# A change to a kernel

A Trainium2 kernel in raw Bass. Each change is traced through the code before it is run; then its result is given, and at the end why.

## The inputs

From the reference program:

~~~python
kernel_name = 'mk_gps_d1_gnn_r32_a7fd4b'
~~~

The reference program's inputs, by name, type and shape:

~~~text
x: float32 [10000, 512]
src: int32 [10000]
dst: int32 [10000]
L0_gnn_label: int32 [1]
L0_gnn_W1_l: float32 [512, 512]
L0_gnn_W1_r: float32 [512, 512]
L0_gnn_b1: float32 [512]
L0_gnn_W2_l: float32 [512, 512]
L0_gnn_W2_r: float32 [512, 512]
L0_gnn_b2: float32 [512]
L0_mix_w_qkv: float32 [512, 1536]
L0_mix_proj_mat: float32 [8, 64, 64]
L0_mix_w_proj: float32 [512, 512]
L0_mix_b_proj: float32 [512]
L0_ffn_Wr: float32 [512, 8]
L0_ffn_br: float32 [8]
L0_ffn_W1: float32 [8, 512, 64]
L0_ffn_b1: float32 [8, 64]
L0_ffn_W2: float32 [8, 64, 512]
L0_ffn_b2: float32 [8, 512]
~~~

## The kernel

This version passes the check below. Parts that the changes do not touch are left out, as marked.

~~~python
from contextlib import ExitStack
import concourse.bass as bass
from concourse import mybir
P = 128
D = 512
KC = D // P
TG = 4
GROUP = TG * P
N = 10000
NG = 4 * -(-N // (4 * GROUP))
NP = NG * GROUP
NT = NG * TG
PAIRS = NG // 2
TRASH = NP - P
HEADS, HD = 8, 64
EXP, EH = 8, 64
SLOTS = 21
AW = 520
LOW = 32
STACK = LOW + EXP
EPS = 1e-5
REG = NP + 2 * P
XT = (NP + EXP * (P - 1)) // P
CH = 13
RING = 5
CW = 1120
TB = 18
ALU = mybir.AluOpType
ACT = mybir.ActivationFunctionType
F32 = mybir.dt.float32
F32R = mybir.dt.float32r
I32 = mybir.dt.int32
U32 = mybir.dt.uint32
def need(eng, sem, value):
    if not (isinstance(value, int) and value <= 0):
        eng.wait_ge(sem, value)
def active(t, lag, count):
    return not isinstance(t, int) or 0 <= t - lag < count
def turns(eng, body, tail, head=1, last=0, skip=0):
    for k in range(skip, 8 * head):
        body(k // 8, k % 8)
    with eng.Fori(head, PAIRS - last) as it:
        for k in range(8):
            body(it, k)
    for k in range(8 * last):
        body(PAIRS - last + k // 8, k % 8)
    for k in range(tail):
        body(PAIRS, k)
def group_turns(eng, body, tail, head=1, last=0):
    for b in range(2 * head):
        body(b // 2, b % 2)
    with eng.Fori(head, PAIRS - last) as it:
        for b in range(2):
            body(it, b)
    for b in range(2 * last):
        body(PAIRS - last + b // 2, b % 2)
    for b in range(tail):
        body(PAIRS + b // 2, b % 2)
def group_steps(body, tail):
    for g in range(NG + tail):
        body(g)
def tile_steps(body, tail):
    for s in range(XT + tail):
        body(s)
def lagged(turn, k, lag, per=8):
    return turn + (k - lag) // per, (k - lag) % per
def build(nc, x, src, dst, w1lT, w1rT, b1, w2lT, w2rT, b2, wqT, wkT, wv, pmat, wproj, bproj,
          wr, br, f1, fb1, f2, fb2, ident_in, tri_in, bmask_in, hmask_in, trash_in, expand_in,
          consts_in, pad_in, out):
    with ExitStack() as ctx:
        def sb(name, shape, dt=F32):
            return ctx.enter_context(nc.sbuf_tensor(name, shape, dt))
        def sem(name):
            return ctx.enter_context(nc.semaphore(name))
        def split_d(name, shape):
            return [nc.dram_tensor(f"{name}_{n}_d", shape, F32) for n in ("high", "low")]
        w1l_d, w2r_d, f2_d = (split_d(w, [P, KC * D]) for w in ("w1l", "w2r", "f2"))
        hT_d = nc.dram_tensor("hT_d", [NG, P, KC * GROUP], F32)
        q_d = nc.dram_tensor("q_d", [NG, P, KC * GROUP], F32)
        r_d = nc.dram_tensor("r_d", [NG, P, KC * GROUP], F32)
        agg1_d = nc.dram_tensor("agg1_d", [NP, AW], F32)
        agg2_d = nc.dram_tensor("agg2_d", [NP, D], F32)
        y_d = nc.dram_tensor("y_d", [NP, D], F32)
        part_d = nc.dram_tensor("part_d", [NG, P, TG * D], F32)
        b2_d = nc.dram_tensor("b2_d", [2, EXP * D], F32)
        xs_d = nc.dram_tensor("xs_d", [EXP * REG, AW], F32)
        agg1_g = agg1_d.ap().rearrange("(g p j) w -> g p (j w)", p=P, j=TG)
        agg2_g = agg2_d.ap().rearrange("(g p j) w -> g p (j w)", p=P, j=TG)
        y_g = y_d.ap().rearrange("(g p j) w -> g p (j w)", p=P, j=TG)
        x_g = x.rearrange("(g p j) w -> g p (j w)", p=P, j=TG)
# ... lines 91 to 93 left out
        bank = [ctx.enter_context(nc.psum_tensor(f"bank{i}", [P, D], F32)) for i in range(8)]
# ... lines 95 to 101 left out
        KS = sb("KS", [P, KC, STACK])
        ksum = sb("ksum", [P, KC])
        rdeg = sb("rdeg", [P, NT])
        arena = sb("arena", [P, SLOTS, TG * D])
        base = nc.sbuf_base - SLOTS * TG * D * 4
        def at(name, first, count=1, dt=F32, shape=None):
            return nc.alloc_sbuf_tensor_at(name, shape or [P, count, TG, D], dt,
                                           offset=base + int(first * TG * D * 4))
        def halves(name, first, count=1):
            return [at(f"{name}_high", first, count, F32R), at(f"{name}_low", first + count, count, F32R)]
# ... lines 112 to 116 left out
        E = at("head_expand", 9.5, dt=F32R, shape=[P, KC, P])
# ... lines 118 to 123 left out
        bagg, baT = at("b_agg", 2, shape=[P, 2, TG, AW]), halves("aggT", 5)
        rin, by, bhT = at("r_in", 7, 2), at("b_y", 10, 2), halves("hT_made", 12)
        W1l, W2l = halves("W1l", 16), spare
        zero = at("zero", 19, shape=[P, TG * AW])
        W2r = halves("W2r", 0)
        mhT, hT = [at("hT_high", 16, 2, F32R), at("hT_low", 2, 2, F32R)], at("hT", 2, 2)
        mqz, mx_ = halves("qz", 5, 2), at("m_x", 10, 2)
        phq = [at("phi_q0", 18), at("phi_q1", 4)]
        W1x = at("W1x", 0, shape=[P, EXP * KC * EH + EH])
        W2a, W2b = at("W2_twice", 16, dt=F32R, shape=[P, EXP, D]), at("W2_low_b2", 19, dt=F32R, shape=[P, EXP, D])
        rp = [at(f"r_part{i}", s, shape=[P, TG, D]) for i, s in ((0, 18), (2, 11), (3, 14))]
        ra = [at(f"r_agg{i}", s, shape=[P, TG, D]) for i, s in enumerate((4, 2, 3, 15))]
        rows = at("r_rows", 5, shape=[P, RING, TG, AW])
        rxn, rxT = at("r_xn", 13, shape=[P, 2, D]), at("r_xnT", 13.5, shape=[P, 2, KC, P])
        b2raw, b2s = at("b2_raw", 13, shape=[P, D]), at("b2_halves", 13.25, dt=F32R, shape=[P, D])
        def word(name, first, shape, dt=F32):
            return nc.alloc_sbuf_tensor_at(name, [P] + shape, dt, offset=base + (12 * TG * D + first) * 4)
# ... lines 141 to 143 left out
        brc, lane, rev, first = word("br", 288, [1]), cst[:, 290:291], cst[:, 296:304], cst[:, 304:312]
        order, idn = cst[:, 824:824 + XT], cst[:, 1040:1040 + NT]
        before, allp = word("r_before", 1120, [P], F32R), word("r_all", 912, [P], F32R)
        eq, sc, onehot, pos = (word(f"r_{n}", 1280 + 32 * i, [TG, EXP], F32R if i == 2 else F32) for i, n in
                               enumerate(("equal", "score", "onehot", "place")))
        pad = at("x_pad", 10.125, shape=[P, AW])
# ... lines 150 to 168 left out
        G = sb("G", [P, 4, D])
        G_low = nc.alloc_sbuf_tensor_at("G_low", [P, 4, D], F32R, offset=nc.sbuf_base - 4 * D * 4)
        S = sb("S", [P, 4, P], F32R)
# ... lines 172 to 175 left out
        O = sb("O", [P, 4, AW])
# ... lines 177 to 183 left out
        rp, lgT = [rp[0], G, *rp[1:]], low
        rd = sb("rd", [P, 2, TG])
        pd = sb("pd", [P, D])
        acc, m0 = pd, low[:, 0, :]
        def pair(name):
            return [sem(f"{name}{b}") for b in range(2)]
# ... lines 190 to 203 left out
        e_mm, e_o, e_sc = sem("edge_summed"), sem("edge_sums_out"), sem("edge_scattered")
# ... lines 205 to 226 left out
        m_ph, m_ht, m_x, m_st = (pair(n) for n in ("mix_phi_in", "mix_hT_in", "mix_x_in", "mix_stored"))
# ... lines 228 to 230 left out
        m_p, m_po = sem("mix_product"), sem("mix_part")
        r_in = [sem(f"r_part_and_agg_in{k}") for k in range(4)]
        r_sc = [sem(f"r_scattered{k}") for k in range(RING)]
        r_x2 = sem("r_rdegree_x2_stats")
# ... lines 235 to 248 left out
        def prepared(eng):
            eng.drain().then_inc(s_prep, 1)
            eng.wait_ge(s_prep, 5)
        def need_apart(eng, sem, value):
            need(eng, sem, value)
            if not isinstance(value, int):
                eng.sem_inc(s_past[eng.engine], 1)
        def flat(buf, b=0):
            return buf[:, b].rearrange("p c n -> p (c n)").bitcast(F32)
        def chunks(psum):
            return psum[:, :].rearrange("p (c n) -> p c n", c=KC)
        def low_half(eng, out_, full, high):
            return eng.tensor_tensor(out_, full, high.bitcast(F32), ALU.subtract)
        def kpn(w):
            return w.rearrange("(c p) n -> p c n", p=P)
        LAG = ({"gather": 2, "stats": 4, "norm": 5, "build": 5, "high": 5, "sum": 6, "scatter": 7},
# ... lines 265 to 271 left out
        def edge_steps(turn, k):
            t = 8 * turn + k
            if isinstance(t, int) and t < 32:
                return mix_edges[t]
            return [lagged(turn, k, -ahead)] if active(t, -ahead, NT + 5) else []
        def item(ph, turn, k, what):
            lag = LAG[ph][what]
            t = 8 * turn + k
            if not active(t, lag, NT):
                return None
            turn_l, kk = lagged(turn, k, lag)
            return t - lag, turn_l, kk // 4, kk % 4
        def edge_load(sp, ph, turn, b):
            g = 2 * turn + b
            need(sp, e_s, ph * NT + 4 * g - 4)
            need(sp, e_gl, ph * NT + 4 * g - 4)
            for to, of in ((esrc[:, b, :], src_g[g]), (edst[:, b, :], dst_g[g]),
                           (erow[:, b, :], dst_row[g].to_broadcast([P, GROUP]))):
                sp.dma_start(to, of).then_inc(e_in[b], 16)
        def gather(pool, ph, i, turn, b, j, table):
            if j == 0:
                need_apart(pool, e_in[b], 48 * (ph * PAIRS + turn + 1))
            need_apart(pool, e_mm, ph * NT + i - 3)
            pool.indirect_dma_start(G[:, j, :], None, table,
                                    bass.IndirectOffsetOnAxis(ap=esrc[:, b, j:j + 1], axis=0)
                                    ).then_inc(e_g[j], 16)
        def edge_gather(pool, ph, turn, k, table, skip=0):
            it = item(ph, turn, k, "gather")
            if it and not (isinstance(it[0], int) and it[0] < skip):
                gather(pool, ph, *it, table)
        def edge_scatter(pool, ph, turn, k, agg, width):
            it = item(ph, turn, k, "scatter")
            if it:
                i, _, b, j = it
                if ph == 0 and isinstance(i, int) and i == 0:
                    pool.wait_ge(s_z1, 16 * NG)
                need_apart(pool, e_o, ph * NT + i + 1)
                need_apart(pool, e_sc, 16 * (ph * NT + i))
                pool.indirect_dma_start(agg, bass.IndirectOffsetOnAxis(ap=eidx[:, 4 * b + j, 0:1], axis=0),
                                        O[:, j, 0:width], None, compute_op=ALU.add).then_inc(e_sc, 16)
        def edge_build(dve, ph, turn, k):
# ... lines 313 to 317 left out
            if j == 0:
                dve.wait_ge(e_in[b], 48 * (ph * PAIRS + turn1 + 1))
                dve.tensor_copy(dstf[:, b, :], edst[:, b, :]).then_inc(e_f, 1)
                dve.wait_ge(e_f, 2 * ug + 1)
# ... lines 322 to 337 left out
        def edge_pe(pe, ph, turn, k, psum):
            it = item(ph, turn, k, "sum")
            if it:
                i, _, _, j = it
                pe.wait_ge(e_s, ph * NT + i + 1)
                need(pe, e_o, ph * NT + i)
                pe.wait_ge(e_gl, ph * NT + i + 1)
                pe.matmul(psum, S[:, j, :], G_high[:, j % 2, :], start=True, stop=False)
                pe.matmul(psum, S[:, j, :], G_low[:, j, :], start=False, stop=True).then_inc(e_mm, 1)
        def edge_out(act, ph, turn, k, psum):
            it = item(ph, turn, k, "sum")
            if it:
                i, _, _, j = it
                act.wait_ge(e_mm, ph * NT + i + 1)
                need(act, e_sc, 16 * (ph * NT + i - 3))
                act.copy(O[:, j, 0:D], psum).then_inc(e_o, 1)
        def edge_high(act, ph, turn, k):
            it = item(ph, turn, k, "high")
            if it:
                i, turn1, b, j = it
                if ph == 0:
                    act.wait_ge(e_n, i + 1)
                else:
                    act.wait_ge(e_g[j], 16 * (NT // 4 + 2 * turn1 + b + 1))
                need(act, e_mm, ph * NT + i - 1)
                act.copy(G_high[:, j % 2, :], G[:, j, :]).then_inc(e_gh, 1)
        def edge_low(pool, ph, turn, k):
            it = item(ph, turn, k, "high")
            if it:
                i, _, _, j = it
                pool.wait_ge(e_gh, ph * NT + i + 1)
                low_half(pool, G_low[:, j, :], G[:, j, :], G_high[:, j % 2, :]).then_inc(e_gl, 1)
# ... lines 370 to 372 left out
        def split_parts(i, q):
            return splits[i][1][0][:, 0, q, :], splits[i][1][1][:, 0, q, :], raw[:, 0, q, :]
# ... lines 375 to 381 left out
        def _(sp):
# ... lines 383 to 404 left out
            def nodes(turn, k):
# ... lines 406 to 421 left out
                if active(g, 0, NG) and j == 3:
                    sp.dma_start(agg2_g[g].rearrange("p (q w) -> p q w", w=D),
                                 zs[:, None, :].bitcast(F32).to_broadcast([P, TG, D])).then_inc(s_z2, 16)
                if isinstance(t, int) and t in split_end:
# ... lines 426 to 430 left out
                    if i + 1 < len(splits):
                        sp.dma_start(raw[:, 0], kpn(splits[i + 1][0])).then_inc(s_raw, 16)
                    else:
                        sp.dma_start(wvs[:, 0], kpn(wv)).then_inc(s_fw, 16)
                if isinstance(t, int) and t == NT - 2:
# ... lines 436 to 447 left out
            def hid_in(turn, b):
                g = 2 * turn + b
                sp.dma_start(flat(rin, b), r_d[g]).then_inc(b_rin[b], 16)
                sp.dma_start(bagg[:, b].rearrange("p j w -> p (j w)"), agg1_g[g]).then_inc(b_agg[b], 16)
# ... lines 452 to 474 left out
                if isinstance(g, int) and g == 2:
                    sp.wait_ge(c_ml, KC)
                    for n in range(2):
                        sp.dma_start(flat(W2r[n]), w2r_d[n][:]).then_inc(s_w1l, 16)
                if isinstance(g, int) and g == 3:
                    sp.dma_start(flat(phq[0]), q_d[0]).then_inc(m_ph[0], 16)
            group_turns(sp, hidden, 1, head=2, last=1)
            for b in range(2):
                sp.wait_ge(b_yst[b], 16 * PAIRS)
                sp.dma_start(flat(mx_, b), x_g[b]).then_inc(m_x[b], 16)
            sp.wait_ge(b_hst, 16 * NG)
            sp.wait_ge(b_yo, NT)
            for to, of in ((cst[:, :], consts_in),
                           (b2raw[0:EXP, :], fb2), (b2raw[LOW:STACK, :], fb2)):
                sp.dma_start(to, of).then_inc(s_craw, 16)
            def w2_in(to, twice, odd, of):
                sp.dma_start(to[HD * twice:HD * twice + HD, odd:EXP:2, :].bitcast(F32),
                             of.ap()[HD * odd:HD * odd + HD].rearrange("h (c n) -> h c n", c=KC)).then_inc(s_f, 16)
            def mix(turn, k):
                b, j = k // 4, k % 4
                g = 2 * turn + b
                known = isinstance(g, int)
                if active(g, 1, NG) and j == 0 and not (known and g < 3):
                    turn1, b1_ = lagged(turn, b, 1, 2)
                    sp.wait_ge(m_p, 4 * (g - 2))
                    sp.dma_start(flat(hT, b1_), hT_d[g - 1]).then_inc(m_ht[b1_], 16)
                if j == 1:
                    if active(g, 3, NG):
                        sp.wait_ge(m_po, 4 * (g - 2))
                        sp.dma_start(part_d[g - 3], flat(mx_, 1 - b)).then_inc(m_st[1 - b], 16)
                    if active(g, 1, NG) and not (known and g < 3):
                        turn1, b1_ = lagged(turn, b, 1, 2)
                        sp.wait_ge(m_st[b1_], 16 * turn1)
                        sp.dma_start(flat(mx_, b1_), x_g[g - 1]).then_inc(m_x[b1_], 16)
                if active(g, -1, NG) and j == 2 and not (known and g < 1):
                    turn1, b1_ = lagged(turn, b, -1, 2)
                    sp.wait_ge(m_qz, 4 * g)
                    sp.dma_start(flat(phq[b1_]), q_d[2 * turn1 + b1_]).then_inc(m_ph[b1_], 16)
                for turn_e, ke in edge_steps(turn, k):
                    if ke % 4 == 2:
                        turn1, b1_ = lagged(turn_e, ke // 4, -1, 2)
                        g1 = 2 * turn1 + b1_
                        if active(g1, 0, NG) and not (isinstance(g1, int) and g1 < 2):
                            edge_load(sp, 1, turn1, b1_)
                if known and g == 3 and j == 3:
                    sp.wait_ge(s_craw, 16 * 3)
                    for to, of in ((wrs[:, :, :], kpn(wr)), (brc[0:EXP, :], br),
                                   (b1s[:, :, :].rearrange("p e h -> p (e h)"), fb1.to_broadcast([P, EXP * EH]))):
                        sp.dma_start(to, of).then_inc(s_craw, 16)
                if known and g == 5 and j == 3:
                    sp.wait_ge(s_b2, 3)
                    for n in range(2):
                        sp.dma_start(b2_d.ap()[n:n + 1].rearrange("a (e n) -> (a e) n", e=EXP),
                                     b2s[LOW * n:LOW * n + EXP, :].bitcast(F32)).then_inc(s_craw, 16)
                if known and g == 6 and j == 3:
                    sp.wait_ge(s_craw, 16 * 8)
                    for n in range(2):
                        sp.dma_start(W2b[HD + n:HD + n + 1, :, :].rearrange("p e n -> p (e n)").bitcast(F32),
                                     b2_d.ap()[n:n + 1]).then_inc(s_f, 16)
                        w2_in(W2b, 0, n, f2_d[1])
            turns(sp, mix, 5, head=4, last=1)
            def part_in(g, k):
                sp.dma_start(rp[k][:, :, :].rearrange("p j n -> p (j n)"), part_d[g]).then_inc(r_in[k], 16)
            def agg_in(g, k):
                sp.dma_start(ra[k][:, :, :].rearrange("p j n -> p (j n)"), agg2_g[g]).then_inc(r_in[k], 16)
            sp.wait_ge(m_st[0], 16 * (PAIRS - 1))
            sp.wait_ge(m_qz, NT)
            part_in(0, 0)
            mix(PAIRS, 5)
            sp.wait_ge(e_mm, 2 * NT)
            part_in(1, 1)
            mix(PAIRS + 1, 1)
            sp.wait_ge(m_p, NT)
            part_in(3, 3)
            sp.wait_ge(e_sc, 16 * 2 * NT)
            agg_in(0, 0)
            agg_in(1, 1)
            sp.wait_ge(m_st[1], 16 * PAIRS)
            part_in(2, 2)
            agg_in(2, 2)
            agg_in(3, 3)
            sp.wait_ge(m_st[0], 16 * PAIRS)
            def route(g):
                k = g % 4
                if g >= 4:
                    sp.wait_ge(r_x2, 13 * (g - 3) - 2)
                    part_in(g, k)
                    agg_in(g, k)
                if g == 17:
                    sp.dma_start(pad[:, :], pad_in).then_inc(r_pad, 16)
                    sp.dma_start(W1x[:, 0:EXP * KC * EH], f1).then_inc(s_f, 16)
                if g == 16:
                    for twice in range(2):
                        for odd in range(2):
                            w2_in(W2a, twice, odd, f2_d[0])
            group_steps(route, 0)
            sp.wait_ge(r_pad, 16)
            sp.wait_ge(r_tb, 1)
            for e in range(0, EXP, 2):
                end = sp.value_load(runi[0:1, e:e + 1], min_val=0, max_val=EXP * REG - P)
                sp.dma_start(xs_d[bass.ds(end, P), :], pad[:, :]).then_inc(r_pad, 16)
            for k in range(RING):
                sp.wait_ge(r_sc[k], 16 * NT // RING)
            sp.wait_ge(r_pad, 16 * (EXP + 1))
            sp.wait_ge(r_tb, TB)
            def expert(s):
                need(sp, x_xn, s - 5)
                row = sp.value_load(tabS[0:1, s:s + 1], min_val=0, max_val=EXP * REG - P)
                sp.dma_start(xs[:, s % 16, :], xs_d[bass.ds(row, P), :]).then_inc(x_in[s % 8], 16)
            tile_steps(expert, 0)
            for k in range(4):
                sp.wait_ge(x_sc[k], 16 * -(-(XT - k) // 4))
        @block.gpsimd
        def _(pool):
# ... lines 589 to 599 left out
            def split(i, q):
                high, lo, full = split_parts(i, q)
                pool.wait_ge(s_hi, 4 * i + q + 1)
                low_half(pool, lo, full, high).then_inc(s_split, 1)
            def nodes(turn, k):
# ... lines 605 to 620 left out
                if active(t, 4, NT):
                    rows = 128 if not (isinstance(t, int) and t - 4 >= NT - TG) else (N - (NP - GROUP)) // TG
                    pool.wait_ge(a_phi, t - 3)
                    need(pool, a_ks, t - 4)
                    pool.tensor_tensor(acc[0:rows, :], acc[0:rows, :], low[0:rows, k % 4, :], ALU.add
                                       ).then_inc(a_ks, 1)
                edge_low(pool, 0, turn, k)
# ... lines 628 to 632 left out
            for b in range(2):
                pool.wait_ge(b_yst[b], 16 * PAIRS)
            pool.wait_ge(s_z2, 16 * NG)
            def mix(turn, k):
                t = 8 * turn + k
                edges = edge_steps(turn, k)
                for te in edges:
                    edge_low(pool, 1, *te)
                    edge_gather(pool, 1, *te, y_d.ap())
                for te in edges:
                    edge_scatter(pool, 1, *te, agg2_d.ap(), D)
            turns(pool, mix, 8, head=4, last=1)
            pool.wait_ge(e_sc, 16 * 2 * NT)
            def route(g):
                k, k3 = g % RING, (g - 3) % RING
                if active(g, 3, NG):
                    pool.wait_ge(r_ch, CH * (g - 2))
                    for j in range(TG):
                        pool.indirect_dma_start(xs_d.ap(), bass.IndirectOffsetOnAxis(ap=place[:, k3, j, 0:1], axis=0),
                                                rows[:, k3, j, :], None).then_inc(r_sc[k3], 16)
                if active(g, 0, NG):
                    pool.wait_ge(r_x2, 13 * (g + 1))
                    pool.tensor_scalar(veps[:, :], rows[:, k, :, D + 1], EPS, None, ALU.add)
                    pool.tensor_scalar(rows[:, k, :, D + 2], rows[:, k, :, D], -1.0, None, ALU.mult).then_inc(r_v, 1)
                    pool.wait_ge(r_v, 3 * g + 1)
                    pool.tensor_tensor(rows[:, k, :, D + 1], veps[:, :], nhalf[:, :], ALU.pow).then_inc(r_v, 1)
                    pool.wait_ge(r_v, 3 * g + 2)
                    pool.tensor_tensor(rows[:, k, :, D + 2], rows[:, k, :, D + 2], rows[:, k, :, D + 1], ALU.mult
                                       ).then_inc(r_v, 1)
            group_steps(route, 3)
            def expert(s):
                if active(s, 9, XT):
                    i4 = (s - 9) % 4
                    pool.wait_ge(x_o, s - 8)
                    pool.indirect_dma_start(out, bass.IndirectOffsetOnAxis(ap=xid[:, i4, 0:1], axis=0),
                                            xo[:, i4, :], None).then_inc(x_sc[i4], 16)
            tile_steps(expert, 9)
        @block.scalar
        def _(act):
            for i in range(2 * KC):
                act.wait_ge(k_pe, i + 1)
                act.copy((Wk if i < KC else Wq)[0][:, 0, i % KC, :], bank[i][:, :]).then_inc(k_hi, 1)
            act.wait_ge(s_w, 16 * (len(consts) + 2))
            act.wait_ge(s_zero, 1)
# ... lines 677 to 736 left out
            for c in range(KC):
                act.wait_ge(c_m, c + 1)
                if c == 0:
                    act.wait_ge(c_ks, 4)
                act.copy(M[0][:, 0, c, :], m0 if c == 0 else bank[c][:, :]).then_inc(c_mh, 1)
            act.wait_ge(s_late, 16 * len(late))
            act.wait_ge(s_z2, 16 * NG)
# ... lines 744 to 746 left out
            def y_out(turn, b, j):
                act.wait_ge(b_y, 4 * (2 * turn + b) + j + 1)
                act.copy(by[:, b, j, :], bank[4 + j % 2][:, :]).then_inc(b_yo, 1)
# ... lines 750 to 772 left out
            act.wait_ge(b_hl, NT)
            def mix(turn, k):
                t = 8 * turn + k
                edges = edge_steps(turn, k)
                if active(t, 1, NT) and k % 4 == 1:
                    g = 2 * turn + k // 4
                    act.wait_ge(m_z, g + 1)
                    need(act, m_zb, 4 * g)
                    act.copy(zs[0:STACK, :], pd[0:STACK, :]).then_inc(m_zh, 1)
                for te in edges[0:1]:
                    edge_high(act, 1, *te)
                if active(t, 3, NT):
                    turn3, kk = lagged(turn, k, 3)
                    act.wait_ge(m_qz, t - 2)
                    need(act, m_p, 4 * (2 * turn3 + kk // 4 - 1))
                    act.copy(mqz[0][:, kk // 4, kk % 4, :], low[:, kk % 4, :]).then_inc(m_qh, 1)
                if active(t, 4, NT):
                    turn4, kk = lagged(turn, k, 4)
                    if kk % 4 == 0:
                        act.wait_ge(m_ht[kk // 4], 16 * (turn4 + 1))
                    act.copy(mhT[0][:, kk // 4, kk % 4, :], hT[:, kk // 4, kk % 4, :]).then_inc(m_hh, 1)
                for te in edges[0:1]:
                    edge_out(act, 1, *te, bank[7][:, :])
                for te in edges[1:]:
                    edge_high(act, 1, *te)
                    edge_out(act, 1, *te, bank[7][:, :])
                if isinstance(t, int) and t == 16:
                    act.wait_ge(s_craw, 16 * 3)
                    act.copy(b2s[LOW:STACK, :], b2raw[LOW:STACK, :]).then_inc(s_b2, 1)
                    act.copy(b2s[0:EXP, :], b2raw[0:EXP, :]).then_inc(s_b2, 1)
            act.wait_ge(b_yst[1], 16 * (PAIRS - 1))
            for j, steps in enumerate(((0, 1), (2, 3), (4,), ())):
                y_out(PAIRS - 1, 1, j)
# ... lines 806 to 808 left out
            def route(g):
                k, k1 = g % 2, (g - 1) % RING
                def normal(j):
                    i = 4 * (g - 1) + j
                    if j == 0:
                        act.wait_ge(r_v, 3 * g)
                    need(act, r_tr, i - 1)
                    act.activation(rxn[:, j % 2, :], rows[:, k1, j, 0:D], ACT.Identity,
                                   bias=rows[:, k1, j, D + 2:D + 3], scale=rows[:, k1, j, D + 1:D + 2]
                                   ).then_inc(r_xn, 1)
                def turned(j):
                    i = 4 * (g - 1) + j
                    act.wait_ge(r_tr, i + 1)
                    need(act, r_l, i - 1)
                    act.copy(rxT[:, j % 2, :, :], chunks(bank[j % 2])).then_inc(r_ev, 1)
                if active(g, 1, NG):
                    normal(0)
                    normal(1)
                    turned(0)
                if active(g, 2, NG):
                    act.wait_ge(r_ch, CH * (g - 2) + 2)
                    act.activation(te[:, :], td[:, :], ACT.Exp).then_inc(r_e, 1)
                if active(g, 1, NG):
                    normal(2)
                    turned(1)
                    normal(3)
                    turned(2)
                    turned(3)
                    act.wait_ge(r_l, 4 * g)
                    need(act, r_l2, g - 2)
                    act.activation(lgT[0:EXP, 1 - k, :], bank[3 - k][0:EXP, :], ACT.Identity,
                                   bias=brc[0:EXP, 0:1]).then_inc(r_lt, 1)
# ... lines 841 to 843 left out
            for e in range(1, EXP, 2):
                end = act.value_load(runi[0:1, e:e + 1], min_val=0, max_val=EXP * REG - P)
                act.dma_start(xs_d[bass.ds(end, P), :], pad[:, :]).then_inc(r_pad, 16)
            def expert(s):
                k, b = s % 16, s % 2
# ... lines 849 to 864 left out
        def _(dve):
# ... lines 866 to 948 left out
            for c in range(KC):
                dve.wait_ge(c_mh, c + 1)
                low_half(dve, M[1][:, 0, c, :], m0 if c == 0 else bank[c][:, :], M[0][:, 0, c, :]
                         ).then_inc(c_ml, 1)
            def mean(turn, b):
                g = 2 * turn + b
                agg = bagg[:, b]
                dve.wait_ge(b_agg[b], 16 * (turn + 1))
                dve.tensor_scalar(rd[:, b, :], agg[:, :, D], 1.0, None, ALU.max).then_inc(b_d, 1)
                dve.wait_ge(b_d, 2 * g + 1)
                dve.reciprocal(rd[:, b, :], rd[:, b, :]).then_inc(b_d, 1)
                dve.wait_ge(b_d, 2 * g + 2)
                dve.tensor_copy(rdeg[:, bass.ds(4 * g, TG)], rd[:, b, :])
                for j in range(TG):
                    dve.tensor_scalar(agg[:, j, 0:D], agg[:, j, 0:D], rd[:, b, j:j + 1], None,
                                      ALU.mult).then_inc(b_ag, 1)
            def hidden(turn, b):
# ... lines 966 to 975 left out
                def low_of(o):
                    dve.wait_ge(b_hh, 4 * g + o + 1)
                    low_half(dve, bhT[1][:, 0, o, :], low[:, o, :], bhT[0][:, 0, o, :]).then_inc(b_hl, 1)
# ... lines 979 to 989 left out
            dve.wait_ge(b_hst, 16 * NG)
            def mix(turn, k):
                t = 8 * turn + k
                if active(t, 1, NT) and k % 4 == 1:
                    g = 2 * turn + k // 4
                    dve.wait_ge(m_zh, g + 1)
                    low_half(dve, zs[LOW:STACK, :], pd[LOW:STACK, :], zs[LOW:STACK, :]).then_inc(m_zl, 1)
                if active(t, 3, NT):
                    turn3, kk = lagged(turn, k, 3)
                    dve.wait_ge(m_zb, t - 2)
                    dve.tensor_tensor(low[:, kk % 4, :], phq[kk // 4][:, 0, kk % 4, :], bank[kk % 2][:, :],
                                      ALU.mult).then_inc(m_qz, 1)
                for te in edge_steps(turn, k):
                    edge_build(dve, 1, *te)
                if active(t, 9, NT):
                    turn9, kk = lagged(turn, k, 9)
                    xr = mx_[:, kk // 4, kk % 4, :]
                    if kk % 4 == 0:
                        dve.wait_ge(m_x[kk // 4], 16 * (turn9 + 1))
                    dve.wait_ge(m_p, t - 8)
                    dve.tensor_tensor(xr, bank[4 + kk % 2][:, :], xr, ALU.add).then_inc(m_po, 1)
                if active(t, 4, NT):
                    turn4, kk = lagged(turn, k, 4)
                    dve.wait_ge(m_qh, t - 3)
                    low_half(dve, mqz[1][:, kk // 4, kk % 4, :], low[:, kk % 4, :],
                             mqz[0][:, kk // 4, kk % 4, :]).then_inc(m_ql, 1)
                    dve.wait_ge(m_hh, t - 3)
                    low_half(dve, mhT[1][:, kk // 4, kk % 4, :], hT[:, kk // 4, kk % 4, :],
                             mhT[0][:, kk // 4, kk % 4, :]).then_inc(m_hl, 1)
                if active(t, 0, NT) and k % 4 == 0:
                    g = 2 * turn + k // 4
                    dve.wait_ge(m_den, g + 1)
                    need(dve, m_zl, g)
                    dve.reciprocal(pd[0:STACK, :], bank[2][0:STACK, :]).then_inc(m_z, 1)
                if isinstance(t, int) and t == 17:
                    dve.wait_ge(s_b2, 1)
                    low_half(dve, b2s[LOW:STACK, :], b2raw[LOW:STACK, :], b2s[LOW:STACK, :]).then_inc(s_b2, 1)
            turns(dve, mix, 9, head=4, last=1)
            dve.wait_ge(s_craw, 16 * 8)
            dve.tensor_copy(run[:, :], first)
            dve.memset(rows[:, 0:4, :, D:AW], 0.0)
            dve.tensor_copy(before[:, :], cst[:, 0:P])
            dve.tensor_copy(allp[:, :], cst[:, P:2 * P])
            dve.tensor_copy(xh[HD:P, :, 1, :], cst[HD:P, None, P:2 * P].to_broadcast([HD, 2, P]))
            def over(small):
                return small[:, :, None].to_broadcast([P, TG, EXP])
            def each(row):
                return row[:, None, :].to_broadcast([P, TG, EXP])
            def route(g):
                k, k3 = g % RING, (g - 3) % RING
                n = CH * (g - 2)
                def x2(j):
                    if not active(g, 0, NG):
                        return
                    i = 13 * g + 3 * j + 1
                    row = rows[:, k, j, 0:D]
                    if j == 0:
                        dve.tensor_copy(rd[:, g % 2, :], rdeg[:, bass.ds(4 * g, TG)]).then_inc(r_x2, 1)
                        need(dve, r_sc[k], 64 * (g // RING))
                        dve.wait_ge(r_in[g % 4], 32 * (g // 4 + 1))
                        dve.wait_ge(r_x2, 13 * g + 1)
                    dve.scalar_tensor_tensor(row, ra[g % 4][:, j, :], rd[:, g % 2, j:j + 1], rp[g % 4][:, j, :],
                                             ALU.mult, ALU.add).then_inc(r_x2, 1)
                    dve.wait_ge(r_x2, i + 1)
                    dve.bn_stats(st[:, :], row).then_inc(r_x2, 1)
                    dve.wait_ge(r_x2, i + 2)
                    dve.bn_aggr(rows[:, k, j, D:D + 2], st[:, :]).then_inc(r_x2, 1)
                def best():
                    logit = bank[4 + g % 2][:, 0:TG * EXP].rearrange("p (j e) -> p j e", j=TG)
                    dve.wait_ge(r_l2, g - 1)
                    dve.tensor_reduce(mx[:, :], logit, axis=mybir.AxisListType.X, op=ALU.max).then_inc(r_ch, 1)
                    dve.wait_ge(r_ch, n + 1)
                    dve.tensor_tensor(td[:, :], mx[:, :], mx[:, :], ALU.subtract).then_inc(r_ch, 1)
                    dve.tensor_tensor(eq[:, :, :], logit, over(mx), ALU.is_equal).then_inc(r_ch, 1)
                    dve.wait_ge(r_ch, n + 3)
                    dve.tensor_tensor(sc[:, :, :], eq[:, :, :], each(rev), ALU.mult).then_inc(r_ch, 1)
                    dve.wait_ge(r_ch, n + 4)
                    dve.tensor_reduce(m2[:, :], sc[:, :, :], axis=mybir.AxisListType.X, op=ALU.max).then_inc(r_ch, 1)
                    dve.wait_ge(r_ch, n + 5)
                    dve.tensor_tensor(onehot[:, :, :], over(m2), each(rev), ALU.is_equal).then_inc(r_ch, 1)
                def places():
                    n = CH * (g - 3)
                    dve.tensor_copy(rows[:, k3, :, D + 4], idn[:, bass.ds(4 * (g - 3), TG)])
                    dve.wait_ge(r_rk, g - 2)
                    dve.tensor_tensor(pos[:, :, :], bank[6][:, 0:TG * EXP].rearrange("p (j e) -> p j e", j=TG),
                                      each(run), ALU.add).then_inc(r_ch, 1)
                    dve.wait_ge(r_e, g - 2)
                    dve.reciprocal(rt[:, :], te[:, :]).then_inc(r_ch, 1)
                    dve.wait_ge(r_ch, n + 7)
                    dve.tensor_tensor(pos[:, :, :], pos[:, :, :], onehot[:, :, :].bitcast(F32), ALU.mult
                                      ).then_inc(r_ch, 1)
                    dve.wait_ge(r_ch, n + 8)
                    dve.tensor_tensor(rows[:, k3, :, D + 3], te[:, :], rt[:, :], ALU.mult).then_inc(r_ch, 1)
                    dve.wait_ge(r_ch, n + 9)
                    dve.tensor_reduce(pf[:, :], pos[:, :, :], axis=mybir.AxisListType.X, op=ALU.add).then_inc(r_ch, 1)
                    dve.tensor_tensor(run[:, :], run[:, :], bank[6][:, 64:64 + EXP], ALU.add).then_inc(r_ch, 1)
                    dve.wait_ge(r_ch, n + 11)
                    dve.tensor_copy(place[:, k3, :, 0], pf[:, :]).then_inc(r_ch, 1)
                if g == 2:
                    dve.wait_ge(m_st[0], 16 * PAIRS)
                    dve.memset(rows[:, 4:RING, :, D:AW], 0.0)
                x2(0)
                if active(g, 3, NG):
                    places()
                x2(1)
                x2(2)
                if active(g, 2, NG):
                    best()
                x2(3)
            group_steps(route, 3)
            def made(n, ins):
                ins.then_inc(r_tb, 1)
                dve.wait_ge(r_tb, n)
            one, most = slice(0, 1), slice(0, EXP - 1)
            dve.wait_ge(r_ch, CH * NG)
            made(1, dve.tensor_copy(runi[one, :], run[one, :]))
            made(2, dve.scalar_tensor_tensor(cn[:, :], run[:, :], P - 1.0, first, ALU.add, ALU.subtract))
            made(3, dve.tensor_scalar(nt[:, :], cn[:, :], 7, None, ALU.arith_shift_right))
            made(4, dve.tensor_copy(ntf[:, :], nt[:, :]))
            dve.tensor_scalar(jump[:, :], ntf[:, :], -float(P), float(REG), ALU.mult, ALU.add)
            made(5, dve.tensor_copy(until[:, 0:1], ntf[:, 0:1]))
            for e in range(1, EXP - 1):
                made(5 + e, dve.tensor_tensor(until[:, e:e + 1], until[:, e - 1:e], ntf[:, e:e + 1], ALU.add))
            made(12, dve.scalar_tensor_tensor(gone[:, :], until[:, most], lane, jump[:, most], ALU.is_le, ALU.mult,
                                              accum_out=tabf[:, 1:2]))
            made(13, dve.tensor_scalar(past[:, :], until[:, most], lane, 0.0, ALU.is_le, ALU.add,
                                       accum_out=tabf[:, 0:1]))
# ... lines 1117 to 1124 left out
            def next_expert(u):
                if 0 <= u < XT:
                    expert_of[u] = dve.value_load(tabE[0:1, u:u + 1], min_val=0, max_val=EXP - 1)
            def expert(s):
# ... lines 1129 to 1138 left out
                if active(s, 4, XT):
# ... lines 1140 to 1142 left out
                    dve.tensor_tensor(xhs[:, b, :].rearrange("p (a h) -> p a h", a=2),
                                      bank[2 + b][:, None, 0:EH].to_broadcast([P, 2, EH]),
                                      b1s[:, bass.ds(e, 1), :].to_broadcast([P, 2, EH]), ALU.add).then_inc(x_hs, 1)
                if active(s, 6, XT):
                    dve.wait_ge(x_r, s - 5)
# ... lines 1148 to 1153 left out
        def _(pe):
            pe.wait_ge(s_wk, 16 * (2 + HEADS))
            for i in range(2 * KC):
                w = wkTs if i < KC else wqTs
                for c in range(KC):
                    last = pe.matmul(bank[i][:, c * P:(c + 1) * P], w[:, 0, c, (i % KC) * P:(i % KC + 1) * P],
# ... lines 1160 to 1163 left out
            THREE = ((0, 0), (0, 1), (1, 0))
            def product(out_, lhs, rhs, start=True, stop=True, fourth=None):
                for c in range(KC):
                    if c == KC - 1 and fourth:
                        pe.wait_ge(*fourth)
                    for i, (l, r) in enumerate(THREE):
                        last = pe.matmul(out_, lhs(l, c), rhs(r, c), start=start and c == 0 and i == 0,
                                         stop=stop and c == KC - 1 and i == 2)
                return last
            def turn_tile(psum, row):
                for c in range(KC):
                    last = pe.transpose(psum[:, c * P:(c + 1) * P], row[:, c * P:(c + 1) * P], ident[:, :])
                return last
            def nodes(turn, k):
# ... lines 1178 to 1187 left out
                if item(0, turn, k, "sum"):
                    need(pe, a_tl, t - 2 if not isinstance(t, int) else min(t - 2, NT))
                edge_pe(pe, 0, turn, k, bank[5][:, :])
                if active(t, 3, NT):
                    turn3, k3 = lagged(turn, k, 3)
                    b3, j3 = k3 // 4, k3 % 4
                    pe.wait_ge(a_tl, t - 2)
                    need(pe, a_phi, t - 3)
# ... lines 1196 to 1246 left out
            def y_product(g, j):
                need(pe, b_yo, 4 * (g - 1) + j - 1)
                product(bank[4 + j % 2][:, :], lambda n, c: bhT[n][:, 0, c, j * P:(j + 1) * P],
                        lambda n, c: W2l[n][:, 0, c, :], fourth=(b_hl, 4 * g) if j == 0 else None
                        ).then_inc(b_y, 1)
# ... lines 1252 to 1272 left out
            def denominators(turn, b):
                g = 2 * turn + b
                pe.wait_ge(m_ph[b], 16 * (turn + 1))
                need(pe, m_z, g)
                for c in range(KC):
                    last = pe.matmul(bank[2][0:STACK, :], KS[:, c, :], phq[b][:, 0, c, :],
                                     start=c == 0, stop=c == KC - 1)
                last.then_inc(m_den, 1)
            def spread(turn, k):
                t = 8 * turn + k
                if active(t, 2, NT):
                    turn2, k2 = lagged(turn, k, 2)
                    if k2 % 4 == 0:
                        pe.wait_ge(m_zl, 2 * turn2 + k2 // 4 + 1)
                    need(pe, m_qz, t - 3)
                    pe.matmul(bank[k2 % 2][:, :], E[:, k2 % 4, :], zs[:, :], start=True, stop=True
                              ).then_inc(m_zb, 1)
# ... lines 1290 to 1302 left out
            pe.wait_ge(s_w1l, 64)
            def mix(turn, k):
                t, b, j = 8 * turn + k, k // 4, k % 4
                late = isinstance(t, int) and t == 8
                if active(t, 0, NT) and j == 0 and not late:
                    denominators(turn, b)
                spread(turn, k)
                edges = edge_steps(turn, k)
                for te in edges[0:1]:
                    edge_pe(pe, 1, *te, bank[7][:, :])
                if active(t, 8, NT):
                    turn8, kk = lagged(turn, k, 8)
                    b8, j8 = kk // 4, kk % 4
                    if j8 == 0:
                        pe.wait_ge(m_hl, t - 8 + 4)
                        pe.wait_ge(m_ql, t - 8 + 4)
                    need(pe, m_po, t - 9)
                    pp, cols = bank[4 + j8 % 2][:, :], slice(j8 * P, (j8 + 1) * P)
                    product(pp, lambda n, c: mhT[n][:, b8, c, cols], lambda n, c: W2r[n][:, 0, c, :],
                            stop=False)
                    product(pp, lambda n, c: mqz[n][:, b8, c, cols], lambda n, c: M[n][:, 0, c, :],
                            start=False).then_inc(m_p, 1)
                if late:
                    denominators(turn, b)
                for te in edges[1:]:
                    edge_pe(pe, 1, *te, bank[7][:, :])
# ... lines 1329 to 1332 left out
            def route(g):
                k = g % 2
                def logits(j):
                    i = 4 * (g - 1) + j
                    pe.wait_ge(r_ev, i + 1)
                    if j == 0:
                        need(pe, r_lt, g - 2)
                    for c in range(KC):
                        last = pe.matmul(bank[3 - k][0:EXP, j * P:(j + 1) * P], wrs[:, c, :], rxT[:, j % 2, c, :],
                                         start=c == 0, stop=c == KC - 1)
                    last.then_inc(r_l, 1)
                def turn_logits():
                    pe.wait_ge(r_lt, g - 1)
                    need(pe, r_ch, CH * (g - 4) + 3)
                    for j in range(TG):
                        last = pe.transpose(bank[4 + k][:, EXP * j:EXP * (j + 1)],
                                            lgT[0:EXP, k, j * P:(j + 1) * P], ident[0:EXP, 0:EXP])
                    last.then_inc(r_l2, 1)
                def turn_row(j):
                    i = 4 * (g - 1) + j
                    pe.wait_ge(r_xn, i + 1)
                    need(pe, r_ev, i - 1)
                    turn_tile(bank[j % 2], rxn[:, j % 2, :]).then_inc(r_tr, 1)
                def rank():
                    pe.wait_ge(r_ch, CH * (g - 2) + 6)
                    chosen = onehot[:, :, :].rearrange("p j e -> p (j e)")
                    pe.matmul(bank[6][:, 0:TG * EXP], before[:, :], chosen, start=True, stop=False)
                    for j in range(1, TG):
                        pe.matmul(bank[6][:, EXP * j:TG * EXP], allp[:, :], chosen[:, 0:EXP * (TG - j)],
                                  start=False, stop=j == TG - 1)
                    for j in range(TG):
                        last = pe.matmul(bank[6][:, 64:64 + EXP], allp[:, :], onehot[:, j, :],
                                         start=j == 0, stop=j == TG - 1)
                    last.then_inc(r_rk, 1)
                if active(g, 2, NG):
                    turn_logits()
                if active(g, 1, NG):
                    turn_row(0)
                    turn_row(1)
                    logits(0)
                    turn_row(2)
                    logits(1)
                if active(g, 2, NG):
                    rank()
                if active(g, 1, NG):
                    turn_row(3)
                    logits(2)
                    logits(3)
# ... lines 1381 to 1388 left out
            def next_expert(u):
                if 0 <= u < XT:
                    expert_of[u] = pe.value_load(tabE[0:1, u:u + 1], min_val=0, max_val=EXP - 1)
# ... lines 1392 to 1420 left out
def kernel(x, src, dst, L0_gnn_label, L0_gnn_W1_l, L0_gnn_W1_r, L0_gnn_b1, L0_gnn_W2_l, L0_gnn_W2_r,
# ... lines 1422 to 1426 left out
    def lay(a):
        return np.ascontiguousarray(a)
# ... lines 1429 to 1448 left out
    arrays = {
# ... lines 1450 to 1467 left out
        "expand_in": (np.arange(EXP * EH).reshape(1, KC, P) // EH
                      == np.arange(EXP)[:, None, None]).astype(np.float32),
# ... lines 1470 to 1473 left out
    for name, a in arrays.items():
        feeds["in_" + name] = a
        args[name] = nc.dram_tensor("in_" + name, a.shape, mybir.dt.from_np(a.dtype),
                                    kind="ExternalInput").ap()
    out = nc.dram_tensor("out", (NP + XT * P, D), F32, kind="ExternalOutput").ap()
# ... lines 1479 to 1482 left out
~~~

## The check

Each version is built for the chip and then run in the instruction-level simulator with its race detector on. The run must end, and the outputs must be finite and agree with the reference within bounds. A version can fail by a data race, a semaphore race, a deadlock, NaN or inf, wrong values, a read of memory that it has not written, or a refusal by the build. The simulator fills memory that was never written with NaN and refuses most reads of bytes that still belong to an earlier tile.

## Change 1, to the kernel above

~~~diff
--- before.py
+++ after.py
@@ -12,6 +12,7 @@
 NT = NG * TG
 PAIRS = NG // 2
 TRASH = NP - P
+ORDER = [0, NG - 2, NG - 1, *range(3, NG - 2), 1, 2]
 HEADS, HD = 8, 64
 EXP, EH = 8, 64
 SLOTS = 21
@@ -499,7 +500,7 @@
                     sp.wait_ge(m_p, 4 * (g - 2))
                     sp.dma_start(flat(hT, b1_), hT_d[g - 1]).then_inc(m_ht[b1_], 16)
                 if j == 1:
-                    if active(g, 3, NG):
+                    if active(g, 3, NG - 2):
                         sp.wait_ge(m_po, 4 * (g - 2))
                         sp.dma_start(part_d[g - 3], flat(mx_, 1 - b)).then_inc(m_st[1 - b], 16)
                     if active(g, 1, NG) and not (known and g < 3):
@@ -534,26 +535,20 @@
                         w2_in(W2b, 0, n, f2_d[1])
             turns(sp, mix, 5, head=4, last=1)
             def part_in(g, k):
-                sp.dma_start(rp[k][:, :, :].rearrange("p j n -> p (j n)"), part_d[g]).then_inc(r_in[k], 16)
+                sp.dma_start(rp[k][:, :, :].rearrange("p j n -> p (j n)"), part_d[ORDER[g]]).then_inc(r_in[k], 16)
             def agg_in(g, k):
-                sp.dma_start(ra[k][:, :, :].rearrange("p j n -> p (j n)"), agg2_g[g]).then_inc(r_in[k], 16)
+                sp.dma_start(ra[k][:, :, :].rearrange("p j n -> p (j n)"), agg2_g[ORDER[g]]).then_inc(r_in[k], 16)
             sp.wait_ge(m_st[0], 16 * (PAIRS - 1))
+            sp.wait_ge(m_st[1], 16 * (PAIRS - 1))
             sp.wait_ge(m_qz, NT)
             part_in(0, 0)
-            mix(PAIRS, 5)
-            sp.wait_ge(e_mm, 2 * NT)
-            part_in(1, 1)
-            mix(PAIRS + 1, 1)
-            sp.wait_ge(m_p, NT)
-            part_in(3, 3)
             sp.wait_ge(e_sc, 16 * 2 * NT)
             agg_in(0, 0)
+            sp.wait_ge(m_p, NT)
             agg_in(1, 1)
-            sp.wait_ge(m_st[1], 16 * PAIRS)
-            part_in(2, 2)
             agg_in(2, 2)
+            part_in(3, 3)
             agg_in(3, 3)
-            sp.wait_ge(m_st[0], 16 * PAIRS)
             def route(g):
                 k = g % 4
                 if g >= 4:
@@ -1044,11 +1039,14 @@
                     i = 13 * g + 3 * j + 1
                     row = rows[:, k, j, 0:D]
                     if j == 0:
-                        dve.tensor_copy(rd[:, g % 2, :], rdeg[:, bass.ds(4 * g, TG)]).then_inc(r_x2, 1)
+                        dve.tensor_copy(rd[:, g % 2, :], rdeg[:, bass.ds(4 * ORDER[g], TG)]).then_inc(r_x2, 1)
                         need(dve, r_sc[k], 64 * (g // RING))
-                        dve.wait_ge(r_in[g % 4], 32 * (g // 4 + 1))
+                        dve.wait_ge(r_in[g % 4], 32 * (g // 4 + 1) - 16 * (g % 4 in (1, 2)))
+                        if g in (1, 2):
+                            dve.wait_ge(m_po, NT)
                         dve.wait_ge(r_x2, 13 * g + 1)
-                    dve.scalar_tensor_tensor(row, ra[g % 4][:, j, :], rd[:, g % 2, j:j + 1], rp[g % 4][:, j, :],
+                    part = mx_[:, 0, j, :] if g == 1 else rp[g % 4][:, j, :]
+                    dve.scalar_tensor_tensor(row, ra[g % 4][:, j, :], rd[:, g % 2, j:j + 1], part,
                                              ALU.mult, ALU.add).then_inc(r_x2, 1)
                     dve.wait_ge(r_x2, i + 1)
                     dve.bn_stats(st[:, :], row).then_inc(r_x2, 1)
@@ -1069,7 +1067,7 @@
                     dve.tensor_tensor(onehot[:, :, :], over(m2), each(rev), ALU.is_equal).then_inc(r_ch, 1)
                 def places():
                     n = CH * (g - 3)
-                    dve.tensor_copy(rows[:, k3, :, D + 4], idn[:, bass.ds(4 * (g - 3), TG)])
+                    dve.tensor_copy(rows[:, k3, :, D + 4], idn[:, bass.ds(4 * ORDER[g - 3], TG)])
                     dve.wait_ge(r_rk, g - 2)
                     dve.tensor_tensor(pos[:, :, :], bank[6][:, 0:TG * EXP].rearrange("p (j e) -> p j e", j=TG),
                                       each(run), ALU.add).then_inc(r_ch, 1)
@@ -1086,7 +1084,7 @@
                     dve.wait_ge(r_ch, n + 11)
                     dve.tensor_copy(place[:, k3, :, 0], pf[:, :]).then_inc(r_ch, 1)
                 if g == 2:
-                    dve.wait_ge(m_st[0], 16 * PAIRS)
+                    dve.wait_ge(r_x2, 13 * g)
                     dve.memset(rows[:, 4:RING, :, D:AW], 0.0)
                 x2(0)
                 if active(g, 3, NG):
~~~

### Trace

1. Hunks in order.
   - `ORDER` is a new constant list.
   - SP `mix`: the store of `mx_` to `part_d` narrows from `active(g, 3, NG)` to `active(g, 3, NG - 2)`; it touches `m_st` and `m_po`.
   - `part_in` and `agg_in` index DRAM by `ORDER[g]`. The SP prologue drops `mix(PAIRS, 5)`, `mix(PAIRS + 1, 1)`, the `e_mm` wait, both `m_st[..] >= 16 * PAIRS` waits, `part_in(1, 1)` and `part_in(2, 2)`. It gains `m_st[1] >= 16 * (PAIRS - 1)`, and `agg_in(0, 0)` moves ahead of the `m_p` wait.
   - DVE `x2`: `rdeg` is indexed by `ORDER[g]`, the `r_in` target changes, an `m_po` wait is added, and the `part` operand becomes `mx_[:, 0]` at g=1.
   - DVE `places`: `idn` is indexed by `ORDER[g - 3]`.
   - DVE at g=2: the `m_st[0]` wait becomes `r_x2 >= 13 * g` before the memset of `rows[:, 4]`.

2. Constants. `NG = 4 * ceil(10000 / 2048)` = 20, so NP=10240, NT=80 and PAIRS=10. `ORDER` is [0, 18, 19, 3..17, 1, 2]: 3+15+2 = 20 entries, each group once. Every `ORDER[g]` for g in 0..19 and every `ORDER[g - 3]` in `places` (active for g-3 in 0..19) is in range.

3. Store count. In the Fori, turns 4 to 8, g is symbolic and the store always runs, for groups g-3 = 5..14. The static head handles 0..4, since its g reaches 7. Turn 9 gives 15 and 16. Tail `mix(10, 1)` has g=20 and g-3=17, below 18, so group 17 is stored from `mx_[1]`. The tail ends at k=4. Stored groups are 0..17, nine per parity, so each `m_st` ends at 144 = 16 * (PAIRS - 1).

4. Which waits read `m_st`? The x loads wait `16 * turn1`, at most 144 for groups 18 and 19. Group 18 loads at g=19, just after the store of 16; group 19 loads at g=20, just after the store of 17. Both are reachable. The SP prologue waits 144 on each. The DVE wait for 160 is gone, and so are the two on SP. No printed wait asks for more than 144. Lines 806-808, 841-843 and 1329-1332 are left out and are not judged.

5. Did the two deleted `mix` calls do anything else? At (10, 5), g=21 and j=1, so `active(21, 1, 20)` is false and the j==2 branch is not taken. At (11, 1), g=22 with the same result. `edge_steps` is active only while t + ahead < 85; t=89 yields nothing, and the step at t=85 leads to g1=21, for which `active(g1, 0, NG)` is false, so it loads nothing. Only the stores of groups 18 and 19 are lost.

6. Where do partial sums 18 and 19 stay? `mx_` is at slots 10 and 11. Group 18 has parity 0, slot 10; group 19 has parity 1, slot 11. `rp` becomes [slot 18, G, slot 11, slot 14]. At g=1 (`ORDER` 18) the operand is `mx_[:, 0, j, :]`, slot 10. At g=2 (`ORDER` 19) it is `rp[2]`, slot 11. Its offset is `base + 11 * TG * D * 4`, exactly the second index of `mx_`, with the same F32 type and [TG, D] layout. So the bytes read under `r_part2` were written by DVE under `m_x`. Could the alias count as unwritten? Both are fixed-address allocations over one arena, no tile is released in between, and the bytes were written by `dve.tensor_tensor(xr, ...)`. The read is of written bytes.

7. Order of that write and read. Both are on DVE. The Trainium skill's VectorE page warns that DRAIN does not make a same-engine read-after-write safe and that a semaphore is needed. `dve.wait_ge(m_po, NT)` supplies it: `m_po` is incremented once per tile, and with tail 9 the last t is 88, tile 79, so 80 is reached. The wait is made at g=1 and again at g=2, before the first read.

8. Is anything writing slots 10 or 11 before those reads? `part_in(2, 2)` is gone; the next writer of `rp[2]` is `part_in(6, 2)`, after `r_x2 >= 13 * 3 - 2` = 37, the last `scalar_tensor_tensor` of g=2 (13*2 + 11 = 37). That holds.

9. `rows` starts at slot 5 and holds 5*4*520 = 10400 floats, 160 floats into slot 10. The memset of `rows[:, 4:RING, :, D:AW]` touches slot 10 floats 152..159, which are inside `mx_[:, 0, 0]`. It now waits `r_x2 >= 26`. Each group gives 1 + 3*4 = 13, so 26 means g=0 and g=1 have finished, including all reads of `mx_[:, 0]`. Those increments are issued before the wait on the same queue, so it cannot hang. No store reads slot 10 any more, so the lost `m_st[0]` wait protects nothing. `pad` at 10.125 is filled at SP g=17, after `r_x2` passes 13*14 - 2; closed.

10. `r_in` counts. For k=0 and k=3 both DMAs run, so 32 per round. For k=1 and k=2 the first round has only `agg_in`: 16, and the wait is 32 - 16. At g=5 it is 64 - 16 = 48 = 16 + 32. At g=17 it is 160 - 16 = 144 = 16 + 4*32. Can round-1 increments meet the round-0 wait early? `part_in(5, 1)` waits `r_x2 >= 24`, after the reads of g=1, so no. Each wait takes the full sum of the DMAs issued on its `r_in` up to then, so the DMA page's warning about two DMAs in flight on one semaphore does not bite.

11. Slots filled in the prologue. `part_in(0, 0)` writes slot 18 (`phq[0]`), after `m_qz >= 80`. `agg_in(0, 0)` now precedes the `m_p` wait and writes slot 4 (`phq[1]`). Its readers are the DVE products counted by `m_qz`, and the PE denominators, which those products follow through `m_z`, `m_zl` and `m_zb`. `agg_in(1, 1)` and `agg_in(2, 2)` write slots 2 and 3, shared by `hT` and `hT_low`; PE reads end by `m_p >= 80`, which precedes them. Slots 14 and 15 also follow `m_p`, as before. G is first refilled at g=5; SP has by then waited `e_sc >= 16 * 2 * NT`, which follows `e_o` and so `e_mm`, covering the readers of G and `G_low`.

12. DRAM. `part_d[ORDER[g]]` is read for 0, 3..17, 1 and 2, all stored; SP waited 144 on both `m_st` before the first read. `part_d[18]` and `part_d[19]` are never read. `agg2_g` reads all follow `e_sc`. No cycle: the scatters and `m_p` depend on nothing SP issues after its `mix` steps.

13. Node identity. In `route`, aggregate, part, `rdeg` and `idn` all follow `ORDER`. The transposes, logits, ranks, `run` and `place` go by ring position only. No printed `route` treats group 19 specially, so its padding rows behave alike at position 2. A token's place inside its expert changes, while its id travels in column D+4.

14. Operands: `mx_[:, 0, j, :]` is [P, D] F32 in SBUF, legal as `in1` beside `ra` and the `rd` scalar, all starting at partition 0.

15. Weighing: no fault found. The riskiest access is the in-place read of groups 18 and 19 from slots 10 and 11, closed by `dve.wait_ge(m_po, NT)`, with the overlapping memset closed by `dve.wait_ge(r_x2, 13 * g)`. The remaining doubt is an unprinted wait on `m_st`. The forecast is a pass.

Verdict before the run: it passes the check (chance of passing: 90 in 100).

### Result

The version read memory that it had not written, or went out of bounds.

~~~text
RuntimeError: Attempt to read data for sbuf tensor r_part2_103 (id: 71) accessed memory that's potentially conflicting with
  - m_x_96 (line 109, 
~~~

## Trying a fix

The message refuses a read through `r_part2`, because the bytes potentially conflict with `m_x`; it is cut inside that entry, so any further entries are unseen. `rp[2]` is `r_part2` at slot 11. `mx_` starts at slot 10 with count 2, so slot 11 is `mx_[:, 1]`. The change removed `part_in(2, 2)`, the only write through `r_part2` before g=2. Its `part` line names `mx_` only for g == 1, so g == 2 reads `rp[2]` while those bytes still belong to `m_x`, last written by the mix phase's `xr` add. Waits cannot cure that: the read has to use the tensor that wrote the bytes. Restoring the DMA would undo the change. The g == 1 read already uses `mx_`; from g == 5 and g == 6, `part_in` writes `rp[1]` and `rp[2]` before their reads.

~~~diff
--- before.py
+++ after.py
@@ -1046,5 +1046,5 @@
                             dve.wait_ge(m_po, NT)
                         dve.wait_ge(r_x2, 13 * g + 1)
-                    part = mx_[:, 0, j, :] if g == 1 else rp[g % 4][:, j, :]
+                    part = mx_[:, g - 1, j, :] if g in (1, 2) else rp[g % 4][:, j, :]
                     dve.scalar_tensor_tensor(row, ra[g % 4][:, j, :], rd[:, g % 2, j:j + 1], part,
                                              ALU.mult, ALU.add).then_inc(r_x2, 1)
~~~

Group 19 is now read through `mx_[:, 1]`, the tensor that wrote it, at the same address and shape, after `m_po >= 80`. The memset of `rows[:, 4]` reaches only the first 160 floats of slot 10, so slot 11 is intact. `part_in(6, 2)` still waits for `r_x2 >= 37`, the last such read. No count changes. The remaining risk is a later fault that the stop hid, such as a left-out wait on `m_st`; a pass is likely. Chance of passing: 88 in 100.

The patched version passed the check.

The pass confirms that reading group 19's sum through `mx_[:, 1]` satisfies the check, and the feared later fault did not appear; the doubt about a wait on `m_st` was a guess at left-out lines. The patch only quiets the check: address, waits and values are those of the failing version. It gives up no part of the change. The patched version was not run on a chip.

## Why change 1 failed

The deciding rule comes from the check's text and the message: ownership goes by the tile that last wrote the bytes, not by address. Before the change, `part_in(2, 2)` wrote the buffer under its own name before DVE read it. By the printed code the failing version would fetch the right bytes, so only the checker objects; no chip run is shown.

The trace in hindsight. Step 6 went wrong. It found the exact pair, `rp[2]` over the second index of `mx_`, and asked whether the alias counts as unwritten. It then closed with "no tile is released in between, and the bytes were written". That assumed the checker follows bytes whatever their name, though the check states that it "refuses most reads of bytes that still belong to an earlier tile". The printed code showed the contrast: g=1 reads under the writer's name, while g=2 does not.

Step 8 noted that `part_in(2, 2)` is gone and that the next writer of `rp[2]` is `part_in(6, 2)`, but took this only as reassurance. Step 15 consequently ranked the in-place reads as closed by `m_po`, which settles order but not ownership.

Of the deciding steps, 3, 7, 9 and 10 hold: 144 on each `m_st`, `m_po` at 80 before the reads, 13 increments of `r_x2` per group, and 48 at g=5.

To carry over. When a change deletes the load into a buffer that shares its address with another allocation and leaves the data in place, check that each remaining read goes through the allocation through which those bytes were last written; the same address and a correct wait do not satisfy this checker.
